# A change to a kernel

A Trainium2 kernel in raw Bass. Each change is traced through the code before it is run; then its result is given, and at the end why.

## The inputs

From the reference program:

~~~python
kernel_name = 'mk_prb_d2_jaxref_r8_e3fe69'
~~~

The reference program's inputs, by name, type and shape:

~~~text
L0_attn_x: float32 [8, 512, 128]
L0_attn_Wqkv: float32 [384, 128]
L0_attn_bqkv: float32 [384]
L0_attn_gq: float32 [128]
L0_attn_gk: float32 [128]
L0_attn_Wout: float32 [128, 128]
L0_attn_bout: float32 [128]
L0_attn_gout: float32 [128]
L0_ffn_weight: float32 [128, 128]
L0_ffn_bias: float32 [128]
L1_attn_key: float32 [256, 2, 128]
L1_attn_value: float32 [256, 2, 128]
L1_attn_mag_q: float32 []
L1_attn_dir_q: float32 [128, 128]
L1_attn_A_q: float32 [8, 128]
L1_attn_B_q: float32 [128, 8]
L1_attn_bias_q: float32 [128]
L1_attn_mag_v: float32 []
L1_attn_dir_v: float32 [128, 128]
L1_attn_A_v: float32 [8, 128]
L1_attn_B_v: float32 [128, 8]
L1_attn_bias_v: float32 [128]
L1_attn_k_w: float32 [128, 128]
L1_attn_k_b: float32 [128]
L1_attn_out_w: float32 [128, 128]
L1_attn_out_b: float32 [128]
L1_ffn_w_gate: float32 [16, 128]
L1_ffn_w1_e: float32 [16, 64, 128]
L1_ffn_w3_e: float32 [16, 64, 128]
L1_ffn_w2_e: float32 [16, 128, 64]
L1_ffn_w1_s: float32 [128, 128]
L1_ffn_w3_s: float32 [128, 128]
L1_ffn_w2_s: float32 [128, 128]
~~~

## The kernel

This version passes the check below. Parts that the changes do not touch are left out, as marked.

~~~python
from contextlib import ExitStack
import numpy as np
import concourse.bass as bass
from concourse import mybir
ALU = mybir.AluOpType
ACT = mybir.ActivationFunctionType
AX_X = mybir.AxisListType.X
F32 = mybir.dt.float32
F32R = mybir.dt.float32r
I32 = mybir.dt.int32
P = 128
NB, L, D = 8, 512, 128
NJ = L // P
NT = NB * NJ
H, HD = 16, 8
# ... lines 16 to 19 left out
NE, EF = 16, 64
NG, EG = 4, NE // 4
TOPG, TOPK = 2, 4
NH = NT // 2
NPAIR = 6
NS = NE * EF // P + 1
FW = NS * P
QKV = 3 * D
QKVG = QKV + NE
# ... lines 29 to 33 left out
SCALE = HD ** -0.5
NSLOT = 2 * NJ
TH = NB // 2
NBIAS = QKV + 2 * D + QKVG
NROOT = 5 * NJ
NPART = (NS - 1) // 2
# ... lines 40 to 42 left out
def build(nc, d, out):
    with ExitStack() as ctx:
        def sb(name, shape, dt=F32):
            return ctx.enter_context(nc.sbuf_tensor(name, shape, dt))
        early = ctx.enter_context(ExitStack())
        def sba(name, shape, dt=F32):
            return early.enter_context(nc.sbuf_tensor(name, shape, dt))
        def bank(name):
            return ctx.enter_context(nc.psum_tensor(name, [P, 512], F32))
        def sem(name):
            return ctx.enter_context(nc.semaphore(name))
        def bc(ap, axis, n):
            ap = ap.unsqueeze(axis)
            shape = list(ap.shape)
            shape[axis] = n
            return ap.to_broadcast(shape)
        def f32(ap):
            return ap.bitcast(F32)
        def after(eng, s, n):
            if isinstance(n, int) and n <= 0:
                return
            eng.wait_ge(s, n)
        x = sb("x", [P, NB, NJ, D])
        ident = sb("ident", [P, P])
        qkv2 = sb("qkv2", [P, NB, NJ, QKVG])
        xT_hi = sb("xT_hi", [P, NB, NJ, P], F32R)
        xT_lo = sb("xT_lo", [P, NB, NJ, P], F32R)
        w1_hi = sb("w1_hi", [P, FW], F32R)
        w1_lo = sb("w1_lo", [P, FW], F32R)
        w3_hi = sb("w3_hi", [P, FW], F32R)
        w3_lo = sb("w3_lo", [P, FW], F32R)
# ... lines 74 to 80 stand in the diff
        rope_a = sba("rope_a", [P, NJ, 2 * D])
        rope_b = sba("rope_b", [P, NJ, 2 * D])
# ... lines 83 to 109 left out
        vu_n = sba("vu_n", [P, 4, 2])
        w_l1 = sba("w_l1", [P, QKVG])
        wl1_hi = sba("wl1_hi", [P, QKVG], F32R)
        wl1_lo = sba("wl1_lo", [P, QKVG], F32R)
# ... lines 114 to 127 left out
        vk_bd = sba("vk_bd", [P, D + H])
        den = sba("den", [P, 2, NJ, H])
# ... lines 130 to 135 stand in the diff
        table = nc.dram_tensor("comb_table", (NE, 2, NJ, TH, P), F32).ap()
        def tiles(b):
            return b[:, :].rearrange("p (j f) -> p j f", j=NJ)
# ... lines 139 to 146 left out
        ld_w3 = sem("ld_w3")
        ld_w2 = sem("ld_w2")
        comb_kept = sem("comb_kept")
# ... lines 150 to 165 left out
        wl1_scaled = sem("wl1_scaled")
        wl1_hi_ready = sem("wl1_hi_ready")
        wl1_ready = sem("wl1_ready")
        w1_hi_ready = sem("w1_hi_ready")
        w1_ready = sem("w1_ready")
        w3_hi_ready = sem("w3_hi_ready")
        w3_ready = sem("w3_ready")
        stats1_ready, stats2_ready = sem("stats1_ready"), sem("stats2_ready")
# ... lines 174 to 177 left out
        LNV, RSQ = 2, 5
# ... lines 179 to 210 left out
        xn2T_hi = sem("xn2T_hi")
        xn2T_lo = sem("xn2T_lo")
# ... lines 213 to 246 stand in the diff
        r_sig = sem("r_sig")
        r_step = sem("r_step")
        comb_ready = sem("comb_ready")
        combT_ps = sem("combT_ps")
        combT_ready = sem("combT_ready")
        g_ps = sem("g_ps")
        u_ps = sem("u_ps")
        sg_ready = sem("sg_ready")
        sgc_ready = sem("sgc_ready")
        hid_ready = sem("hid_ready")
        y_ps = sem("y_ps")
        yT_ready = sem("yT_ready")
        qk_prod = sem("qk_prod")
        qk_red = sem("qk_red")
        s_max = sem("s_max")
        s_sub = sem("s_sub")
        p_ready = sem("p_ready")
        pv_prod = sem("pv_prod")
        pv_red = sem("pv_red")
        p_sum = sem("p_sum")
        att_ready = sem("att_ready")
        attT_ps = sem("attT_ps")
        attT_ready = sem("attT_ready")
        yback_ps = sem("yback_ps")
        fin_ready = sem("fin_ready")
        fin_free = sem("fin_free")
        stored = sem("stored")
        STEPS = NB + 4
# ... lines 275 to 278 left out
        def run(i, k, part):
            c = chunk(i, k)
            if c is not None:
                part(c)
# ... lines 283 to 295 left out
        def pipeline(eng, step, last_step=None):
            for i in range(STEPS - 1):
                step(i)
            (last_step or step)(STEPS - 1)
        def at(i, n):
            return isinstance(i, int) and i == n
        def after_first(i):
            return not isinstance(i, int) or i > 0
        def before_last(i):
# ... lines 305 to 323 stand in the diff
            eng.sem_inc(waited[eng.engine], 1)
        block = ctx.enter_context(nc.Block())
        @block.sync
        def _(sp):
            xv = d["x"].rearrange("b (j p) f -> p b j f", p=P)
            sp.dma_start(x[:, 0], xv[:, 0]).then_inc(ld_x[0], 16)
            sp.dma_start(wqkv[:, :], d["wqkvT"]).then_inc(ld_w0, 16)
            sp.dma_start(rope_c[:, :, 0, :], d["c_cos"]).then_inc(ld_rope, 16)
            sp.dma_start(x[:, 1], xv[:, 1]).then_inc(ld_x[1], 16)
            sp.wait_ge(ld_w0, 48)
# ... lines 334 to 339 stand in the diff
            sp.dma_start(bout2[:, :], d["bout2"].rearrange("(p a) -> p a", a=1)).then_inc(ld_w2, 16)
            sp.sem_inc(fin_free, 2)
            ov = out.rearrange("b (j p) f -> p b j f", p=P)
            def keep_comb(half):
                sp.wait_ge(combT_ready, half + 1)
                settle(sp)
                for k in range(2):
                    for b in range(2):
                        sp.dma_start(table[:, half, :, 2 * k + b, :].rearrange("e j p -> j e p"),
                                     combT[NJ * NE * b:NJ * NE * (b + 1), half, k, :]).then_inc(comb_kept, 16)
            def spread(n, q):
                if n == NSLOT:
                    return
# ... lines 353 to 374 stand in the diff
            keep_comb(0)
# ... lines 376 to 392 stand in the diff
            act.dma_start(wd[:, :], d["w_ffn"]).then_inc(ld_w0, 16)
            act.dma_start(b_sel[:, :], d["c_bsel"]).then_inc(ld_const, 16)
            act.dma_start(ident[:, :], d["c_ident"]).then_inc(ld_const, 16)
# ... lines 396 to 399 left out
            def evac(dst, src, wait, free, signal, count=1):
                act.wait_ge(*wait)
                for f in free:
                    after(act, *f)
                act.activation(dst, src, ACT.Copy).then_inc(signal, count)
# ... lines 405 to 414 left out
            def vu_norm():
                act.wait_ge(vu_norm_ps, 1)
                act.activation(vu_n[:, 0, :], T1[:, 0:2], ACT.Sqrt).then_inc(vu_root, 1)
            def high_part(dst, src, *ready):
                act.wait_ge(*ready[:2])
                act.activation(dst, src, ACT.Copy).then_inc(ready[2], 1)
            def weights_of_step(i):
                if at(i, 2):
                    vu_squares()
                if at(i, 3):
# ... lines 425 to 436 stand in the diff
                                       scale=root[:, 4, k * NJ + j:k * NJ + j + 1])
                return a
            def xn_tiles(c):
                after(act, mx_y, c - 1)
# ... lines 441 to 454 left out
            def qkv_tile(j):
                def part(c):
# ... lines 457 to 463 left out
                    act.activation(v_ext[:, j, 0:D], q[:, 2 * D:QKV], ACT.Copy).then_inc(qkv_act, 1)
# ... lines 465 to 470 left out
                a.then_inc(out_sq, 1)
            def l1_tile(j):
# ... lines 473 to 478 stand in the diff
                act.activation(root[:, 1, :], root[:, 0, :], ACT.Sqrt).then_inc(rooted, 1)
            def step(i):
# ... lines 481 to 493 left out
                run(i, 1, qkv_tile(1))
# ... lines 495 to 504 stand in the diff
                run(i, 2, out_squares)
                run(i, 4, l1_tile(1))
                run_end(i, 4, l1_tile(2))
# ... lines 508 to 521 stand in the diff
                l1_tile(1)(NB - 2)
                act.wait_ge(rsqrt_step, RSQ * (i + 1))
                xn2_tiles(0)(NB - 1)
                xn2_tiles(1)(NB - 1)
# ... lines 526 to 567 stand in the diff
            pool.memset(v_ext[:, :, D:D + H], 1.0).then_inc(ones_set, 1)
            pool.memset(f32(bias2[:, :]), 0.0).then_inc(bias_zeroed, 1)
            at = 0
            for name, w in (("bqkv", QKV), ("bout", D), ("bffn", D)):
                pool.dma_start(b_raw[:, at:at + w], d[name].partition_broadcast(2)).then_inc(ld_bias, 16)
                at += w
            pool.dma_start(b_raw[:, at:at + QKVG], d["bl1"].partition_broadcast(2)).then_inc(ld_bias, 16)
# ... lines 575 to 601 left out
            def rope_add(c):
                after(pool, feat_ready, c)
                after(pool, qfT_ps, c)
                for h in range(2):
                    js = slice(2 * h, 2 * h + 2)
                    pool.wait_ge(qkv_rope, NJ * c + 2 * h + 2)
                    pool.tensor_tensor(rope_ab[:, js].rearrange("p j n f -> p j (n f)"), rope_a[:, js, :],
                                       rope_b[:, js, :], ALU.add).then_inc(rope_sum, 1)
            def residual(c):
# ... lines 611 to 621 stand in the diff
                settle(pool)
                pool.tensor_tensor(prod_qk[:, t % 2], bc(qkv2[:, TH * half + t, j, 0:D], 1, NB),
                                   qkv2[:, :, j, D:2 * D], ALU.mult).then_inc(qk_prod, 1)
            def products_pv(n, j):
                pool.wait_ge(p_ready, n + 1)
                for t in range(TH):
# ... lines 628 to 630 left out
                    pool.tensor_tensor(
                        prod_pv[:, t % 2].rearrange("p (h e) b -> p b h e", e=HD),
                        bc(prob[:, t].rearrange("p h b -> p b h"), 3, HD),
                        qkv2[:, :, j, 2 * D:QKV].rearrange("p b (h e) -> p b h e", e=HD),
                        ALU.mult).then_inc(pv_prod, 1)
# ... lines 636 to 665 stand in the diff
                for j in range(n):
                    t = pe.transpose(bank_[0:rows, j * P:(j + 1) * P], src(j), ident[:, :])
                t.then_inc(signal, 1)
            def mm(o, lhsT, rhs, start, stop):
                return pe.matmul(o, lhsT, rhs, start=start, stop=stop)
# ... lines 671 to 748 left out
            def l1_tile(j):
                def part(c):
# ... lines 751 to 753 left out
                    if at(c, 0) and j == 0:
                        pe.wait_ge(wl1_ready, 1)
                    if isinstance(c, int) and c >= LAST_L1:
                        pe.wait_ge(l1_kept, max(NJ * c + j - 2, NJ * LAST_L1))
                        pe.wait_ge(qkv_act, NT)
                    elif j > 0:
                        pe.wait_ge(l1_kept, NJ * c + j)
                    mm(q[:, 0:QKVG], ones2[:, :], bias_l1, True, False)
                    mm(q[:, 0:QKVG], xT_hi[:, c, j, :], wl1_hi[:, :], False, False)
# ... lines 763 to 768 stand in the diff
                run(i, 2, xd_transposes)
                run_next(i, 5, l1_tile(2))
                run(i, 1, qkv_tile(0))
                run(i, 2, qf_transposes)
                run_next(i, 5, l1_tile(3))
# ... lines 774 to 779 left out
                run(i, 2, attn_transposes(i))
# ... lines 781 to 786 stand in the diff
                    weights_l1()
                if at(i, 2):
                    vu_norm()
# ... lines 790 to 801 stand in the diff
            UB = (T0, T1)
            def down(n, s):
                pe.wait_ge(hid_ready, NS * n + s + 1)
                if s == 0:
                    after(pe, yT_ready, n)
                mm(VK[:, :], w2[:, s, :], hid[:, s % 3, :], s == 0, s == NS - 1).then_inc(y_ps, 1)
# ... lines 808 to 858 stand in the diff
            def stats(k, signal):
                def part(c):
                    if k == 0 and isinstance(c, int):
# ... lines 862 to 866 left out
                    t.then_inc(signal, 1)
                return part
            def ln_values(i):
# ... lines 870 to 878 left out
            def rms_values(i):
                run(i, 1, lambda c: dve.wait_ge(qkv_act, NJ * c + NJ))
                run(i, 2, lambda c: dve.wait_ge(out_sq, c + 1))
                V.tensor_scalar(root[:, 0, 2 * NJ:NROOT], ss[:, :], 1.0 / D, RMS_EPS, ALU.mult, ALU.add)\
                    .then_inc(rms_value, 1)
            def rsqrt(i):
                at = RSQ * i
# ... lines 886 to 938 left out
            def vu_sum():
                dve.wait_ge(vu_ps, 1)
                dve.wait_ge(ld_dora, 160)
                for n in range(2):
                    V.tensor_tensor(w_l1[:, 2 * n * D:(2 * n + 1) * D], dir2[:, n, :], ND0[:, n * D:(n + 1) * D],
                                    ALU.add).then_inc(vu_ready, 1)
# ... lines 945 to 956 left out
            def low_part(dst, src, hi, hi_ready, ready):
                dve.wait_ge(hi_ready, 1)
                V.tensor_tensor(dst, src, f32(hi), ALU.subtract).then_inc(ready, 1)
# ... lines 960 to 1000 left out
            def features(c):
# ... lines 1002 to 1005 left out
            def head_blocks(c):
                dve.wait_ge(vk_ps, c + 1)
                V.tensor_tensor(vk_bd[:, :], VK[:, 0:D + H], headmask[:, :], ALU.mult).then_inc(vk_ready, 1)
            def attention(c):
# ... lines 1010 to 1020 left out
            def projection_scaled(c):
# ... lines 1022 to 1026 left out
            def plus_ffn(c):
                dve.wait_ge(proj_scaled, c + 1)
                dve.wait_ge(ffn_ps, c + 1)
                V.tensor_tensor(l0_sum[:, :, :], l0_sum[:, :, :], tiles(ND1), ALU.add).then_inc(l0_ready, 1)
            def xn2T_lo_part(c):
# ... lines 1032 to 1097 stand in the diff
                r_done[0] += 1
            def routed():
# ... lines 1100 to 1104 left out
            def route_pairs(h):
                dve.wait_ge(r_sig, h + 1)
                s4 = by_group(scores_of(h))
                V.tensor_tensor(pairs[:, :, 0:3], s4[:, :, 0:3], s4[:, :, 1:4], ALU.add)
                V.tensor_tensor(pairs[:, :, 3:5], s4[:, :, 0:2], s4[:, :, 2:4], ALU.add)
                step_of(V.tensor_tensor(pairs[:, :, 5:6], s4[:, :, 0:1], s4[:, :, 3:4], ALU.add))
            def route_groups(h):
                routed()
                if h == 0:
                    V.memset(above[:, :, :, :], 0.0)
                step_of(V.tensor_reduce(gs[:, :], pairs[:, :, :], AX_X, ALU.max))
            def route_above(h):
# ... lines 1117 to 1125 left out
            def route_limits(h):
                routed()
                step_of(V.tensor_reduce(rank[:, :], above[:, :, :, :].rearrange("p t g f -> p (t g) f"), AX_X, ALU.add))
                routed()
                step_of(V.tensor_scalar(limit[:, :], rank[:, :], -3.0, 3.0 * TOPG - 1.0, ALU.mult, ALU.add))
            def route_masked(h):
                routed()
                step_of(V.tensor_tensor(by_group(masked[:, :, :]), by_group(scores_of(h)), bc(limit[:, :], 2, EG),
                                        ALU.min))
            def route_top(h):
                routed()
                for t in range(NH):
                    m = V.max(top[:, t, :], masked[:, t, :])
                step_of(m)
                routed()
                step_of(V.memset(top[:, :, TOPK:8], NONE))
            def route_chosen(h, part):
                if part == 0:
                    routed()
                for t in range(NH // 2 * part, NH // 2 * part + NH // 2):
                    m = V.match_replace(chosen[:, t, :], top[:, t, :], masked[:, t, :], MARK)
                if part == 1:
                    step_of(m)
            def route_weights(h):
                routed()
                step_of(V.scalar_tensor_tensor(wsel[:, :, :], chosen[:, :, :], MARK, scores_of(h), ALU.is_equal,
                                               ALU.mult))
            def route_sums(h):
                routed()
                step_of(V.tensor_reduce(wsum[:, 0, :], wsel[:, :, :], AX_X, ALU.add))
            def route_parts(h):
                routed()
                step_of(V.tensor_scalar(wsum[:, 1, :], wsum[:, 0, :], ROUTE_EPS, None, ALU.add))
                routed()
                step_of(V.reciprocal(wsum[:, 2, :], wsum[:, 1, :]))
            def route_comb(h):
# ... lines 1162 to 1186 stand in the diff
                    dve.wait_ge(sg_ready, NS * n + s + 1)
                    if s % 2 == 0:
                        dve.wait_ge(ld_cw[s // 2], 32 * (n + 1))
                    V.tensor_tensor(sgc[:, k, :], SB[k][:, :], cw[:, s // 2, s % 2, :], ALU.mult)\
                        .then_inc(sgc_ready, 1)
            def hidden(n, s, k):
                if s < NS - 1:
                    dve.wait_ge(sgc_ready, (NS - 1) * n + s + 1)
                else:
                    dve.wait_ge(sg_ready, NS * n + s + 1)
                dve.wait_ge(u_ps, NS * n + s + 1)
                after(dve, y_ps, NS * n + s - 2)
# ... lines 1199 to 1232 stand in the diff
    angle = np.outer(np.arange(L, dtype=f), inv_freq).astype(f).astype(np.float64)
    lay = lambda a: np.ascontiguousarray(np.tile(a, (1, H)).reshape(NJ, P, D).transpose(1, 0, 2)).astype(f)
    cos = np.repeat(np.cos(angle), 2, axis=1)
    sin = np.stack([-np.sin(angle), np.sin(angle)], axis=-1).reshape(L, HD)
    hs = np.kron(np.eye(H), np.ones((HD, 1))).astype(f)
# ... lines 1238 to 1276 left out
~~~

## The check

Each version is built for the chip and then run in the instruction-level simulator with its race detector on. The run must end, and the outputs must be finite and agree with the reference within bounds. A version can fail by a data race, a semaphore race, a deadlock, NaN or inf, wrong values, a read of memory that it has not written, or a refusal by the build. The simulator fills memory that was never written with NaN and refuses most reads of bytes that still belong to an earlier tile. The race detector takes semaphore waits and drains, with what follows from them, as order. Queue order serves between TensorE's matmuls and transposes, except in the row-tile case below; on another engine it does not order a compute instruction's write after an earlier compute instruction's read, whatever the distance. It also counts as data races, when nothing orders them, two engines on one PSUM bank and 32-partition quadrant, reads included; two matmuls from different row tiles of one tiling mode into one bank and quadrant; and two Pool instructions in which different Q7 cores both read or both write the same 16 partitions, the cores being counted from each operand's start partition. A wait on an engine's compute instruction covers its earlier compute instructions. Most reads of SBUF or PSUM bytes last written under another tensor's name are refused, padding included.

## Change 1, to the kernel above

~~~diff
--- before.py
+++ after.py
@@ -74,7 +74,6 @@
         w2 = sb("w2", [P, NS, D])
         wout2 = sb("wout2", [P, D])
         bout2 = sb("bout2", [P, 1])
-        wraw = sb("wraw", [P, FW])
         rope_c = sba("rope_c", [P, NJ, 2, D])
         rope_s = sba("rope_s", [P, NJ, 2, D])
         wqkv = sba("wqkv", [P, QKV])
@@ -130,6 +129,8 @@
         attn = sba("attn", [P, NJ, D])
         attnT = sba("attnT", [P, NJ, P])
         l0_sum = sba("l0_sum", [P, NJ, D])
+        wraw = sba("wraw", [P, FW])
+        w3raw = sba("w3raw", [P, FW])
         T0, T1, Q0, Q1, VK, ND0, ND1, Q2 = (
             bank(n) for n in ("T0", "T1", "Q0", "Q1", "VK", "ND0", "ND1", "Q2"))
         QB = (Q0, Q1)
@@ -213,34 +214,30 @@
         l1_ps = sem("l1_ps")
         l1_kept = sem("l1_kept")
         early.close()
-        routing = ctx.enter_context(ExitStack())
-        def sbr(name, shape, dt=F32):
-            return routing.enter_context(nc.sbuf_tensor(name, shape, dt))
-        sc = sbr("sc", [P, NT, NE])
-        pairs = sbr("pairs", [P, NH * NG, NPAIR])
-        gs = sbr("gs", [P, NH * NG])
-        above = sbr("above", [P, NH, NG, NG])
-        rank = sbr("rank", [P, NH * NG])
-        limit = sbr("limit", [P, NH * NG])
-        masked = sbr("masked", [P, NH, NE])
-        top = sbr("top", [P, NH, 8])
-        chosen = sbr("chosen", [P, NH, NE])
-        wsel = sbr("wsel", [P, NH, NE])
-        wsum = sbr("wsum", [P, 3, NH])
-        comb = sbr("comb", [P, NT, NE])
-        routing.close()
+        sc = sb("sc", [P, NT, NE])
+        pairs = sb("pairs", [P, NH * NG, NPAIR])
+        gs = sb("gs", [P, NH * NG])
+        above = sb("above", [P, NH, NG, NG])
+        rank = sb("rank", [P, NH * NG])
+        limit = sb("limit", [P, NH * NG])
+        masked = sb("masked", [P, NH, NE])
+        top = sb("top", [P, NH, 8])
+        chosen = sb("chosen", [P, NH, NE])
+        wsel = sb("wsel", [P, NH, NE])
+        wsum = sb("wsum", [P, 3, NH])
+        comb = sb("comb", [P, NT, NE])
+        combT = sb("combT", [P, 2, 2, P])
+        cw = sb("cw", [P, NPART, 2, TH * P])
+        prod_qk = sb("prod_qk", [P, 2, NB, D])
         prod_pv = sb("prod_pv", [P, 2, D, NB])
         psum_p = sb("psum_p", [P, 2, TH, H])
         att = sb("att", [P, TH, D])
         attT = sb("attT", [P, TH, P])
-        yT = sb("yT", [P, TH, P])
+        yT = sb("yT", [P, 2, TH, P])
         fin = sb("fin", [P, 2, TH, D])
         sg = sb("sg", [P, 512])
         sgc = sb("sgc", [P, 2, 512])
         hid = sb("hid", [P, 3, 512])
-        cw = sb("cw", [P, NPART, 2, TH * P])
-        combT = sb("combT", [P, 2, 2, P])
-        prod_qk = sb("prod_qk", [P, 2, NB, D])
         scr = sb("scr", [P, 2, TH, H, NB])
         smax = sb("smax", [P, TH, H])
         prob = sb("prob", [P, TH, H, NB])
@@ -305,19 +302,19 @@
             return not isinstance(i, int) or i < STEPS - 1
         def upto(c):
             return min(c, NB) if isinstance(c, int) else c
-        def slots(eng, slot):
-            for n in range(NSLOT):
-                slot(n, n // 2, n % 2)
         SB = (ND0, ND1)
-        COMB_AT = 1
+        NSLICE = NSLOT * NS
+        BASE = (5, 14, 23, 31, 40, 48, 57, 65)
+        LAST = BASE[NSLOT - 1] + 15
+        COMB_AT = BASE[0] + 15
         def comb_bank(h):
             return (T0, Q2)[h]
-        def side(half, s):
-            return (half + s) % 2
-        def follow(n, j, half):
-            if isinstance(n, int) and n == NSLOT - 1:
-                return None
-            return (j, 1) if half == 0 else (j + 1, 0)
+        def side(n, s):
+            return (n + s) % 2
+        def place(n):
+            return n % NJ, n // NJ
+        def units(k):
+            return [(u, k - BASE[u]) for u in range(NSLOT)]
         def blocks(t):
             return t[:, :, :].rearrange("p j (g f) -> p (j g) f", f=MXB)
         def settle(eng):
@@ -334,6 +331,8 @@
             sp.dma_start(x[:, 2:NB], xv[:, 2:NB]).then_inc(ld_x[2], 16)
             sp.dma_start(wraw[:, 0:FW - P], d["w1T"]).then_inc(ld_w1, 16)
             sp.dma_start(wraw[:, FW - P:FW], d["w1sT"]).then_inc(ld_w1, 16)
+            sp.dma_start(w3raw[:, 0:FW - P], d["w3T"]).then_inc(ld_w3, 16)
+            sp.dma_start(w3raw[:, FW - P:FW], d["w3sT"]).then_inc(ld_w3, 16)
             sp.dma_start(w2[:, 0:NS - 1, :], d["w2T"].rearrange("(s p) h -> p s h", p=P)).then_inc(ld_w2, 16)
             sp.dma_start(w2[:, NS - 1, :], d["w2sT"]).then_inc(ld_w2, 16)
             sp.dma_start(wout2[:, :], d["wout2T"]).then_inc(ld_w2, 16)
@@ -353,22 +352,26 @@
                 after(sp, sgc_ready, (NS - 1) * (n - 1) + 2 * q + 2)
                 settle(sp)
                 for r in range(2):
-                    src = table[4 * q + r:4 * q + r + 3:2, n % 2, n // 2].rearrange("s b p -> s (b p)")
+                    j, half = place(n)
+                    src = table[4 * q + r:4 * q + r + 3:2, half, j].rearrange("s b p -> s (b p)")
                     sp.dma_start(cw[64 * r:64 * r + 64, q], src.partition_broadcast(64)).then_inc(ld_cw[q], 16)
-            def slot(n, j, half):
+            def slot(n):
+                if n == NJ - 1:
+                    keep_comb(1)
+                    sp.wait_ge(comb_kept, 128)
                 spread(n + 1, 0)
+                if n > 1:
+                    store(n - 2)
                 spread(n + 1, 1)
-                if n > 0:
-                    store(n - 1)
                 spread(n + 1, 2)
-                if n > 0:
-                    stored_of(n - 1)
+                if n > 1:
+                    stored_of(n - 2)
                 spread(n + 1, 3)
             def store(n):
                 sp.wait_ge(fin_ready, n + 1)
                 settle(sp)
-                half = n % 2
-                sp.dma_start(ov[:, TH * half:TH * half + TH, n // 2, :], fin[:, half]).then_inc(stored, 16)
+                j, half = place(n)
+                sp.dma_start(ov[:, TH * half:TH * half + TH, j, :], fin[:, n % 2]).then_inc(stored, 16)
             def stored_of(n):
                 sp.wait_ge(stored, 16 * n + 16)
                 sp.sem_inc(fin_free, 1)
@@ -376,17 +379,17 @@
             sp.wait_ge(comb_kept, 64)
             for q in range(NPART):
                 spread(0, q)
-            keep_comb(1)
-            sp.wait_ge(comb_kept, 128)
-            slots(sp, slot)
-            store(NSLOT - 1)
-            stored_of(NSLOT - 1)
+            for n in range(NSLOT):
+                slot(n)
+            for n in range(NSLOT - 2, NSLOT):
+                store(n)
+                stored_of(n)
         def exp_of(act):
-            def run(n, half):
+            def run(n):
                 act.wait_ge(s_sub, n + 1)
                 after(act, pv_prod, TH * n)
                 after(act, p_sum, 2 * n)
-                act.activation(prob[:, :, :, :], scr[:, half], ACT.Exp, scale=SCALE).then_inc(p_ready, 1)
+                act.activation(prob[:, :, :, :], scr[:, n % 2], ACT.Exp, scale=SCALE).then_inc(p_ready, 1)
             return run
         @block.scalar
         def _(act):
@@ -425,12 +428,10 @@
                     vu_norm()
                 if at(i, 4):
                     high_part(wl1_hi[:, :], w_l1[:, :], wl1_scaled, 1, wl1_hi_ready)
-                if at(i, STEPS - 3):
+                if at(i, 2):
                     high_part(w1_hi[:, :], wraw[:, :], ld_w1, 32, w1_hi_ready)
-            def load_w3():
-                act.wait_ge(w1_ready, 1)
-                act.dma_start(wraw[:, 0:FW - P], d["w3T"]).then_inc(ld_w3, 16)
-                act.dma_start(wraw[:, FW - P:FW], d["w3sT"]).then_inc(ld_w3, 16)
+                if at(i, 3):
+                    high_part(w3_hi[:, :], w3raw[:, :], ld_w3, 32, w3_hi_ready)
             def normalise_tiles(dst, src, k, which):
                 for j in which:
                     a = act.activation(dst[:, j, :], src[:, j, :], ACT.Identity, bias=shift[:, k, j:j + 1],
@@ -473,6 +474,12 @@
                 def part(c):
                     evac(qkv2[:, c, j, :], l1_bank(c, j)[:, 0:QKVG], (l1_ps, NJ * c + j + 1), [], l1_kept)
                 return part
+            def sigmoid(h):
+                act.wait_ge(l1_kept, NH * (h + 1))
+                b = slice(TH * h, TH * h + TH)
+                act.activation(sc[:, NH * h:NH * h + NH, :],
+                               qkv2[:, b, :, QKV:QKVG].rearrange("p b j e -> p (b j) e"),
+                               ACT.Sigmoid).then_inc(r_sig, 1)
             def norms_rooted(i):
                 act.wait_ge(ln_value, LNV * (i + 1))
                 act.wait_ge(rms_value, i + 1)
@@ -495,10 +502,12 @@
                 if i > 0:
                     run(i, 0, xn_tiles)
                 run(i, 4, xn2T_hi_evac)
+                if at(i, STEPS - 3):
+                    sigmoid(0)
+                    act.activation(vu_n[:, 0, :], vu_n[:, 0, :], ACT.Sqrt)
                 run(i, 1, qkv_tile(2))
                 run(i, 2, attnT_evac)
                 if i == STEPS - 2:
-                    high_part(w3_hi[:, :], wraw[:, :], ld_w3, 32, w3_hi_ready)
                     return
                 run(i, 1, qkv_tile(3))
                 run(i, 4, l1_tile(0))
@@ -508,14 +517,10 @@
                 run_end(i, 4, l1_tile(3))
                 if at(i, 1):
                     evac(wdT[:, :], ND1[:, 0:P], (wdT_ps, 1), [], wdT_ready)
-                if at(i, STEPS - 3):
-                    load_w3()
-            def sigmoid(h):
-                act.wait_ge(l1_kept, NH * (h + 1))
-                b = slice(TH * h, TH * h + TH)
-                act.activation(sc[:, NH * h:NH * h + NH, :],
-                               qkv2[:, b, :, QKV:QKVG].rearrange("p b j e -> p (b j) e"),
-                               ACT.Sigmoid).then_inc(r_sig, 1)
+            def combT_evac(h):
+                act.wait_ge(combT_ps, h + 1)
+                act.activation(combT[:, h], comb_bank(h)[:, 0:2 * P].rearrange("p (k f) -> p k f", k=2), ACT.Copy)\
+                    .then_inc(combT_ready, 1)
             def last_step(i):
                 norms_rooted(i)
                 l1_tile(0)(NB - 2)
@@ -526,42 +531,45 @@
                 l1_tile(2)(NB - 2)
                 l1_tile(3)(NB - 2)
                 xn2T_hi_evac(NB - 1)
-                sigmoid(0)
-                for j in range(NJ):
-                    l1_tile(j)(NB - 1)
+                l1_tile(0)(NB - 1)
+                l1_tile(1)(NB - 1)
+                combT_evac(0)
+                l1_tile(2)(NB - 1)
+                l1_tile(3)(NB - 1)
             weights_l0()
             pipeline(act, step, last_step)
             sigmoid(1)
             exp_done = exp_of(act)
-            def combT_evac(h):
-                act.wait_ge(combT_ps, h + 1)
-                act.activation(combT[:, h], comb_bank(h)[:, 0:2 * P].rearrange("p (k f) -> p k f", k=2), ACT.Copy)\
-                    .then_inc(combT_ready, 1)
-            combT_evac(0)
-            def slot(n, j, half):
-                for s in range(NS):
-                    act.wait_ge(g_ps, NS * n + s + 1)
-                    if s >= 2:
-                        act.wait_ge(sgc_ready, (NS - 1) * n + s - 1)
-                    else:
-                        after(act, hid_ready, NS * n + s - 1)
-                    gated = SB[side(half, s)] if s < NS - 1 else sg
-                    act.activation(gated[:, :], QB[side(half, s)][:, :], ACT.Silu).then_inc(sg_ready, 1)
-                    if n == 0 and s == COMB_AT:
-                        combT_evac(1)
-                    if s == 1:
-                        exp_done(n, half)
-                        yT_evac(n)
-                    if s == 8:
-                        evac(attT[:, :, :], tiles(Q2), (attT_ps, n + 1), [], attT_ready)
+            def gate(n, s):
+                act.wait_ge(g_ps, NS * n + s + 1)
+                if s >= 2:
+                    act.wait_ge(sgc_ready, (NS - 1) * n + s - 1)
+                else:
+                    after(act, hid_ready, NS * n + s - 1)
+                gated = SB[side(n, s)] if s < NS - 1 else sg
+                act.activation(gated[:, :], QB[side(n, s)][:, :], ACT.Silu).then_inc(sg_ready, 1)
+            def attT_evac(u):
+                evac(attT[:, :, :], tiles(Q2), (attT_ps, u + 1), [(yback_ps, u)], attT_ready)
             def yT_evac(n):
-                if isinstance(n, int) and n == 0:
+                if n == 0:
                     return
                 act.wait_ge(y_ps, NS * n)
-                act.activation(yT[:, :, :], tiles(VK), ACT.Identity, bias=bout2[:, 0:1]).then_inc(yT_ready, 1)
+                after(act, yback_ps, n - 2)
+                act.activation(yT[:, (n - 1) % 2], tiles(VK), ACT.Identity, bias=bout2[:, 0:1]).then_inc(yT_ready, 1)
             act.wait_ge(ld_w2, 64)
-            slots(act, slot)
-            yT_evac(NSLOT)
+            for k in range(LAST):
+                n, s = divmod(k, NS)
+                if k < NSLICE:
+                    gate(n, s)
+                for u, p in units(k):
+                    if p == 1:
+                        exp_done(u)
+                    if p == 8:
+                        attT_evac(u)
+                if k == COMB_AT:
+                    combT_evac(1)
+                if s == 1 and n <= NSLOT:
+                    yT_evac(n)
         @block.gpsimd
         def _(pool):
             pool.memset(ones_raw[:, :], 1.0).then_inc(ones_set, 1)
@@ -611,11 +619,18 @@
                 pool.wait_ge(l0_ready, c + 1)
                 settle(pool)
                 pool.tensor_tensor(x[:, c], x[:, c], l0_sum[:, :, :], ALU.add).then_inc(x1_ready, 1)
+            def low_part(dst, src, hi, hi_ready, ready):
+                pool.wait_ge(hi_ready, 1)
+                pool.tensor_tensor(dst, src, f32(hi), ALU.subtract).then_inc(ready, 1)
             def step(i):
                 run(i, 1, mx_over_scale)
                 run(i, 3, residual)
                 run(i, 1, mx_round)
                 run(i, 1, rope_add)
+                if i == 2:
+                    low_part(w1_lo[:, :], wraw[:, :], w1_hi[:, :], w1_hi_ready, w1_ready)
+                if i == 3:
+                    low_part(w3_lo[:, :], w3raw[:, :], w3_hi[:, :], w3_hi_ready, w3_ready)
             pipeline(pool, step)
             def product_qk(n, t, j, half):
                 after(pool, qk_red, TH * n + t - 1)
@@ -636,30 +651,29 @@
             pool.wait_ge(l1_kept, NT)
             for t in range(TH):
                 product_qk(0, t, 0, 0)
-            pool.wait_ge(comb_ready, 2)
             def normalise(n):
                 pool.wait_ge(p_sum, 2 * n + 2)
                 pool.wait_ge(pv_red, TH * n + TH)
                 heads = lambda a: a[:, :, :].rearrange("p t (h e) -> p t h e", e=HD)
                 pool.tensor_tensor(heads(att), heads(att), bc(psum_p[:, 1], 3, HD), ALU.mult)\
                     .then_inc(att_ready, 1)
-            def less_max(n, half):
+            def less_max(n):
                 pool.wait_ge(s_max, n + 1)
-                pool.tensor_tensor(scr[:, half], scr[:, half], bc(smax[:, :, :], 3, NB), ALU.subtract)\
+                pool.tensor_tensor(scr[:, n % 2], scr[:, n % 2], bc(smax[:, :, :], 3, NB), ALU.subtract)\
                     .then_inc(s_sub, 1)
-            def slot(n, j, half):
-                nxt = follow(n, j, half)
+            def unit(n):
                 def next_qk(t):
-                    if nxt is not None:
-                        product_qk(n + 1, t, *nxt)
+                    if n + 1 < NSLOT:
+                        product_qk(n + 1, t, *place(n + 1))
                 next_qk(0)
-                less_max(n, half)
+                less_max(n)
                 next_qk(1)
-                products_pv(n, j)
+                products_pv(n, n % NJ)
                 next_qk(2)
                 next_qk(3)
                 normalise(n)
-            slots(pool, slot)
+            for n in range(NSLOT):
+                unit(n)
         @block.tensor
         def _(pe):
             def transposes(bank_, src, n=NJ, rows=P, signal=None):
@@ -763,6 +777,10 @@
                     mm(q[:, 0:QKVG], xT_hi[:, c, j, :], wl1_lo[:, :], False, False)
                     mm(q[:, 0:QKVG], xT_lo[:, c, j, :], wl1_hi[:, :], False, True).then_inc(l1_ps, 1)
                 return part
+            def comb_transposes(h):
+                pe.wait_ge(comb_ready, h + 1)
+                transposes(comb_bank(h), lambda k: comb[:, NH * h + 2 * NJ * k:NH * h + 2 * NJ * (k + 1), :]
+                           .rearrange("p t e -> p (t e)"), n=2, signal=combT_ps)
             def step(i):
                 run(i, 1, xn_transposes)
                 run(i, 3, ffn_product)
@@ -781,6 +799,8 @@
                 run(i, 4, l1_tile(0))
                 run(i, 2, output_product)
                 run(i, 4, l1_tile(1))
+                if at(i, STEPS - 1):
+                    comb_transposes(0)
                 run_end(i, 4, l1_tile(2))
                 run_end(i, 4, l1_tile(3))
                 if at(i, 1):
@@ -790,12 +810,8 @@
             weights_l0()
             pipeline(pe, step)
             pe.wait_ge(xn2T_lo, NB)
-            def comb_transposes(h):
-                pe.wait_ge(comb_ready, h + 1)
-                transposes(comb_bank(h), lambda k: comb[:, NH * h + 2 * NJ * k:NH * h + 2 * NJ * (k + 1), :]
-                           .rearrange("p t e -> p (t e)"), n=2, signal=combT_ps)
-            comb_transposes(0)
             pe.wait_ge(combT_ready, 1)
+            pe.wait_ge(l1_kept, NT)
             pe.wait_ge(w1_ready, 1)
             pe.wait_ge(w3_ready, 1)
             pe.wait_ge(ld_w2, 64)
@@ -808,51 +824,48 @@
             def down_two_before(n, s):
                 if s >= 2:
                     down(n, s - 2)
-                elif not (isinstance(n, int) and n == 0):
-                    if s == 1:
-                        attention_projection(n - 1)
+                elif n > 0:
                     down(n - 1, NS - 2 + s)
             def attention_transposes(n):
                 pe.wait_ge(att_ready, n + 1)
                 after(pe, fin_ready, n)
                 transposes(Q2, lambda t: att[:, t, :], signal=attT_ps)
-            def attention_projection(n):
+            def output_back(n):
+                pe.wait_ge(yT_ready, n + 1)
                 pe.wait_ge(attT_ready, n + 1)
-                mm(VK[:, :], wout2[:, :], attT[:, :, :].rearrange("p t f -> p (t f)"), False, False)
-            def output_transposes(n):
-                if isinstance(n, int) and n == 0:
-                    return
-                pe.wait_ge(yT_ready, n)
-                pe.wait_ge(attT_ready, n)
-                transposes(Q2, lambda t: yT[:, t, :], signal=yback_ps)
-            def slot(n, j, half):
+                for t in range(TH):
+                    pe.matmul(Q2[:, t * P:(t + 1) * P], yT[:, n % 2, t, :], ident[:, :], is_transpose=True, start=True,
+                              stop=False)
+                    m = mm(Q2[:, t * P:(t + 1) * P], attT[:, t, :], wout2[:, :], False, True)
+                m.then_inc(yback_ps, 1)
+            def gate_and_up(n, s):
+                j, half = place(n)
                 hi = xT_hi[:, TH * half:TH * half + TH, j, :]
                 lo = xT_lo[:, TH * half:TH * half + TH, j, :]
-                for s in range(NS):
-                    w = slice(s * P, (s + 1) * P)
-                    after(pe, sg_ready, NS * n + s - 1)
-                    g = QB[side(half, s)]
-                    mm(g[:, :], w1_hi[:, w], hi, True, False)
-                    mm(g[:, :], w1_hi[:, w], lo, False, False)
-                    mm(g[:, :], w1_lo[:, w], hi, False, True).then_inc(g_ps, 1)
-                    after(pe, hid_ready, NS * n + s - 1)
-                    u = UB[side(half, s)]
-                    mm(u[:, :], w3_hi[:, w], hi, True, False)
-                    mm(u[:, :], w3_hi[:, w], lo, False, False)
-                    mm(u[:, :], w3_lo[:, w], hi, False, True).then_inc(u_ps, 1)
+                w = slice(s * P, (s + 1) * P)
+                after(pe, sg_ready, NS * n + s - 1)
+                g = QB[side(n, s)]
+                mm(g[:, :], w1_hi[:, w], hi, True, False)
+                mm(g[:, :], w1_hi[:, w], lo, False, False)
+                mm(g[:, :], w1_lo[:, w], hi, False, True).then_inc(g_ps, 1)
+                after(pe, hid_ready, NS * n + s - 1)
+                u = UB[side(n, s)]
+                mm(u[:, :], w3_hi[:, w], hi, True, False)
+                mm(u[:, :], w3_hi[:, w], lo, False, False)
+                mm(u[:, :], w3_lo[:, w], hi, False, True).then_inc(u_ps, 1)
+            for k in range(LAST):
+                n, s = divmod(k, NS)
+                if k < NSLICE:
+                    gate_and_up(n, s)
+                if k < NSLICE + 2:
                     down_two_before(n, s)
-                    if n == 0 and s == COMB_AT:
-                        comb_transposes(1)
-                    if s == 3:
-                        output_transposes(n)
-                    if s == NS - 1:
-                        if n == 0:
-                            pe.wait_ge(combT_ready, 2)
-                        attention_transposes(n)
-            slots(pe, slot)
-            for s in range(2):
-                down_two_before(NSLOT, s)
-            output_transposes(NSLOT)
+                for u, p in units(k):
+                    if p == 11:
+                        output_back(u)
+                    if p == 8:
+                        attention_transposes(u)
+                if k == COMB_AT:
+                    comb_transposes(1)
         @block.vector
         def _(dve):
             V = nc.vector
@@ -1032,66 +1045,6 @@
                 dve.wait_ge(xn2T_hi, c + 1)
                 V.tensor_tensor(xT_lo[:, c], tiles(T1), f32(xT_hi[:, c]), ALU.subtract)\
                     .then_inc(xn2T_lo, 1)
-            def step(i):
-                run(i, 1, mx_maxima)
-                rsqrt(i)
-                if i == 0:
-                    rope_table(1)
-                    rope_table(0)
-                if at(i, STEPS - 1):
-                    low_part(w3_lo[:, :], wraw[:, :], w3_hi[:, :], w3_hi_ready, w3_ready)
-                run(i, 2, features)
-                run(i, 3, projection_scaled)
-                if at(i, 3):
-                    vu_scaled(k_l0)
-                run(i, 1, mx_scales)
-                if at(i, 4):
-                    dve.wait_ge(wl1_scaled, 1)
-                    low_part(wl1_lo[:, :], w_l1[:, :], wl1_hi[:, :], wl1_hi_ready, wl1_ready)
-                run(i, 2, head_blocks)
-                run(i, 3, plus_ffn)
-                if at(i, STEPS - 3):
-                    low_part(w1_lo[:, :], wraw[:, :], w1_hi[:, :], w1_hi_ready, w1_ready)
-                run(i, 1, rope_tile(0))
-                run(i, 1, rope_tile(1))
-                run(i, 1, mx_magic)
-                run(i, 2, attention)
-                run(i, 1, rope_tile(2))
-                run(i, 1, rope_tile(3))
-                run(i, 4, xn2T_lo_part)
-                run(i, -1, stats(0, stats1_ready))
-                run(i, 3, stats(1, stats2_ready))
-                if before_last(i):
-                    ln_values(i)
-                    rms_values(i)
-                if at(i, 1):
-                    vu_sum()
-            def scores(n, t, half):
-                u = TH * n + t
-                dve.wait_ge(qk_prod, u + 1)
-                if t == 0:
-                    after(dve, p_ready, n - 1)
-                V.tensor_reduce(scr[:, half, t].rearrange("p h b -> p b h"), prod_qk[:, t % 2].rearrange("p b (h e) -> p b h e", e=HD), AX_X,
-                                ALU.add).then_inc(qk_red, 1)
-            def row_max(n, half):
-                dve.wait_ge(qk_red, TH * n + TH)
-                V.tensor_reduce(smax[:, :, :], scr[:, half], AX_X, ALU.max)\
-                    .then_inc(s_max, 1)
-            def values(n, t):
-                u = TH * n + t
-                dve.wait_ge(pv_prod, u + 1)
-                if t == 0:
-                    after(dve, attT_ps, n)
-                V.tensor_reduce(att[:, t], prod_pv[:, t % 2], AX_X, ALU.add)\
-                    .then_inc(pv_red, 1)
-            def sum_of_p(n):
-                dve.wait_ge(p_ready, n + 1)
-                after(dve, att_ready, n)
-                V.tensor_reduce(psum_p[:, 0], prob[:, :, :, :], AX_X, ALU.add)\
-                    .then_inc(p_sum, 1)
-            def over_sum(n):
-                dve.wait_ge(p_sum, 2 * n + 1)
-                V.reciprocal(psum_p[:, 1], psum_p[:, 0]).then_inc(p_sum, 1)
             r_done = [0]
             def step_of(ins):
                 ins.then_inc(r_step, 1)
@@ -1162,25 +1115,80 @@
                 routed()
                 V.tensor_tensor(comb[:, NH * h:NH * h + NH, :], wsel[:, :, :], bc(wsum[:, 2, :], 2, NE), ALU.mult)\
                     .then_inc(comb_ready, 1)
+            def step(i):
+                run(i, 1, mx_maxima)
+                rsqrt(i)
+                if i == 0:
+                    rope_table(1)
+                    rope_table(0)
+                run(i, 2, features)
+                run(i, 3, projection_scaled)
+                if at(i, 3):
+                    vu_scaled(k_l0)
+                run(i, 1, mx_scales)
+                if at(i, 4):
+                    dve.wait_ge(wl1_scaled, 1)
+                    low_part(wl1_lo[:, :], w_l1[:, :], wl1_hi[:, :], wl1_hi_ready, wl1_ready)
+                run(i, 2, head_blocks)
+                run(i, 3, plus_ffn)
+                if at(i, STEPS - 2):
+                    route_chosen(0, 0)
+                if at(i, STEPS - 1):
+                    route_chosen(0, 1)
+                    route_weights(0)
+                    route_sums(0)
+                    route_parts(0)
+                    route_comb(0)
+                run(i, 1, rope_tile(0))
+                run(i, 1, rope_tile(1))
+                run(i, 1, mx_magic)
+                run(i, 2, attention)
+                run(i, 1, rope_tile(2))
+                run(i, 1, rope_tile(3))
+                run(i, 4, xn2T_lo_part)
+                run(i, -1, stats(0, stats1_ready))
+                run(i, 3, stats(1, stats2_ready))
+                if before_last(i):
+                    ln_values(i)
+                if at(i, STEPS - 3):
+                    route_pairs(0)
+                    route_groups(0)
+                    route_above(0)
+                    route_limits(0)
+                if before_last(i):
+                    rms_values(i)
+                if at(i, STEPS - 3):
+                    route_masked(0)
+                    route_top(0)
+                if at(i, 1):
+                    vu_sum()
+            def scores(n, t):
+                u = TH * n + t
+                dve.wait_ge(qk_prod, u + 1)
+                if t == 0:
+                    after(dve, p_ready, n - 1)
+                V.tensor_reduce(scr[:, n % 2, t].rearrange("p h b -> p b h"), prod_qk[:, t % 2].rearrange("p b (h e) -> p b h e", e=HD), AX_X,
+                                ALU.add).then_inc(qk_red, 1)
+            def row_max(n):
+                dve.wait_ge(qk_red, TH * n + TH)
+                V.tensor_reduce(smax[:, :, :], scr[:, n % 2], AX_X, ALU.max)\
+                    .then_inc(s_max, 1)
+            def values(n, t):
+                u = TH * n + t
+                dve.wait_ge(pv_prod, u + 1)
+                if t == 0:
+                    after(dve, attT_ps, n)
+                V.tensor_reduce(att[:, t], prod_pv[:, t % 2], AX_X, ALU.add)\
+                    .then_inc(pv_red, 1)
+            def sum_of_p(n):
+                dve.wait_ge(p_ready, n + 1)
+                after(dve, att_ready, n)
+                V.tensor_reduce(psum_p[:, 0], prob[:, :, :, :], AX_X, ALU.add)\
+                    .then_inc(p_sum, 1)
+            def over_sum(n):
+                dve.wait_ge(p_sum, 2 * n + 1)
+                V.reciprocal(psum_p[:, 1], psum_p[:, 0]).then_inc(p_sum, 1)
             pipeline(dve, step)
-            for h in range(2):
-                route_pairs(h)
-                route_groups(h)
-                route_above(h)
-                route_limits(h)
-                route_masked(h)
-                route_top(h)
-                route_chosen(h, 0)
-                route_chosen(h, 1)
-                route_weights(h)
-                route_sums(h)
-                route_parts(h)
-                route_comb(h)
-                if h == 0:
-                    scores(0, 0, 0)
-                    scores(0, 1, 0)
-            scores(0, 2, 0)
-            scores(0, 3, 0)
             UB = (T0, T1)
             def weighted(n, s, k):
                 if s < NS - 1:
@@ -1199,34 +1207,58 @@
                 src = sgc[:, k, :] if s < NS - 1 else sg[:, :]
                 V.tensor_tensor(hid[:, s % 3, :], UB[k][:, :], src, ALU.mult)\
                     .then_inc(hid_ready, 1)
-            def residual(n, j, half):
+            def residual(n):
+                j, half = place(n)
                 dve.wait_ge(yback_ps, n + 1)
                 dve.wait_ge(fin_free, n + 1)
-                V.tensor_tensor(fin[:, half], x[:, TH * half:TH * half + TH, j, :], tiles(Q2), ALU.add)\
+                V.tensor_tensor(fin[:, n % 2], x[:, TH * half:TH * half + TH, j, :], tiles(Q2), ALU.add)\
                     .then_inc(fin_ready, 1)
-            def slot(n, j, half):
-                first = isinstance(n, int) and n == 0
-                nxt = follow(n, j, half)
-                before = (n - 1, j, 0) if half else (n - 1, j - 1, 1)
-                for s in range(NS):
-                    if s == 2:
-                        if nxt is not None:
-                            scores(n + 1, 1, nxt[1])
-                        sum_of_p(n)
-                    weighted(n, s, side(half, s))
-                    if s == 0:
-                        row_max(n, half)
-                    if s in (1, 7, 8) and nxt is not None:
-                        scores(n + 1, {1: 0, 7: 2, 8: 3}[s], nxt[1])
-                    if s == 3:
-                        over_sum(n)
-                    if 3 <= s < 3 + TH:
-                        values(n, s - 3)
-                    if s == 4 and not first:
-                        residual(*before)
-                    hidden(n, s, side(half, s))
-            slots(dve, slot)
-            residual(NSLOT - 1, NJ - 1, 1)
+            def attention_of(u, p):
+                first = (-4, -3, -2, -1) if u == 0 else (-8, -7, -2, -1)
+                if p in first:
+                    scores(u, first.index(p))
+                if p == 0:
+                    row_max(u)
+                if p == 2:
+                    sum_of_p(u)
+                if p == 3:
+                    over_sum(u)
+                if 3 <= p < 3 + TH:
+                    values(u, p - 3)
+                if p == 13:
+                    residual(u)
+            def route_second(k):
+                if k == 0:
+                    route_pairs(1)
+                if k == 1:
+                    route_groups(1)
+                if k == 2:
+                    route_above(1)
+                if k == 3:
+                    route_limits(1)
+                if k == 4:
+                    route_masked(1)
+                if k == 5:
+                    route_top(1)
+                if k in (9, 11):
+                    route_chosen(1, (9, 11).index(k))
+                if k == 13:
+                    route_weights(1)
+                if k == 14:
+                    route_sums(1)
+                if k == 15:
+                    route_parts(1)
+                if k == 16:
+                    route_comb(1)
+            for k in range(LAST):
+                n, s = divmod(k, NS)
+                if k < NSLICE:
+                    weighted(n, s, side(n, s))
+                for u, p in units(k):
+                    attention_of(u, p)
+                route_second(k)
+                if k < NSLICE:
+                    hidden(n, s, side(n, s))
 def constants():
     f = np.float32
     inv_freq = (1.0 / f(10000.0) ** (np.arange(0, HD, 2, dtype=f) / f(HD))).astype(f)
~~~

### Trace

1. The hunks, in order.
 - `wraw` moves into `early`; `w3raw` is added there.
 - The routing tensors lose their own stack. `combT`, `cw` and `prod_qk` move up, and `yT` is doubled.
 - The slot helpers become `BASE`, `place`, `units`, with `COMB_AT = BASE[0] + 15`.
 - SP loads `w3raw`. `keep_comb(1)` moves to slot 3, stores lag by two, and `fin` is indexed by `n % 2`.
 - ACT: weights are split at steps 2 and 3, `sigmoid(0)` and a spare Sqrt run at step 9, `combT_evac(0)` runs in the last step, and a flat loop follows.
 - Pool: `low_part` moves here, and units replace slots.
 - PE: `comb_transposes(0)` runs in step 11. `output_back` accumulates into Q2. The flat loop runs k = 0..79.
 - DVE: the first routing half moves into steps 9 to 11, and the second is spread over k = 0..16.

2. Constants: NS = 9, NSLOT = 8, NSLICE = 72, LAST = 65 + 15 = 80, COMB_AT = 20, STEPS = 12, TH = 4.

3. Weights. ACT's `high_part` waits `ld_w1` 32 and `ld_w3` 32, and two DMAs of 16 feed each. Pool's `low_part` waits the hi semaphores, and PE waits `w1_ready` and `w3_ready`. Pool may write SBUF, and the operands are SBUF. Could Pool later overwrite `wraw` bytes it has read itself? Later Pool signals such as `x1_ready` and `rope_sum` feed the other engines, and Pool then waits `l1_kept` NT, so that read is covered.

4. Overlay. `early` begins with rope_c at bytes 0 to 4096, rope_s to 8192, wqkv to 9728 and rope_a to 13824. `sc` through `comb` take 11200 bytes, `combT` ends at 13248 and `cw` at 29632. Does `sigmoid(0)` at step 9 write `sc` over rope_c while DVE may still read it? Stage 1 ends at step 8. The waits in `norms_rooted` on DVE's values sit after the rope tiles, so the overlay is ordered there.

5. `cw` is written by DMA once `comb_kept` reaches 64, which follows `combT_evac(0)`. That evacuation no longer has to follow PE's `l1_tile(2)` and `l1_tile(3)` of chunk 7, which read `wl1_hi`, `wl1_lo`, `ones2` and `bias_l1`. Whether any of these lies below byte 29632 depends on lines 83 to 109, which are left out. The question stays open and carries no weight alone.

6. First routing half. ACT's `sigmoid(0)` waits `l1_kept` 16. DVE's `route_pairs(0)` waits `r_sig` 1 after `ln_values(9)`. `route_comb(0)` precedes `xn2T_lo_part(7)` in step 11. PE transposes into T0 after `comb_ready` 1, and ACT evacuates between l1 tiles 1 and 2. No cycle shows in these printed waits.

7. Spare Sqrt on `vu_n`: ACT wrote those bytes under that name at step 3, and step 9 writes nothing of the new tensors above 9152. It reads written memory.

8. Buffers of two. `residual(3)` at k = 44 needs `fin_free` 4, thus `stored_of(1)` in SP slot 3, behind `spread(4, 2)`, which waits `sgc_ready` 30, reached at k = 32. `residual(7)` needs 2 + 6 = 8, supplied by slot 7's `stored_of(5)`. `yT` has `after(act, yback_ps, n - 2)`. No deadlock is found.

9. `output_back`: the fp32 transpose starts each 128-column piece and the matmul adds with start False. Each `start=True` clears the bank's bits, but the earlier piece is already complete. The Trainium skill's PSUM page says an fp32 transpose does set the bits, so the add takes effect. The operands also match: `attT.T @ wout2` is the transpose of the old product.

10. Bank Q2 has three PE writers in the flat loop: `attention_transposes(u)` at p = 8, `output_back(u)` at p = 11 and `comb_transposes(1)` at k = 20. For u = 0 these fall at k = 13 and 16, with `residual(0)` reading Q2 on DVE at k = 18.
 Does PE at k = 20 overwrite Q2 before that read? `comb_ready` 2 comes from k = 16, too early. But `after(pe, hid_ready, NS * n + s - 1)` at k = 20 asks for 19, which is `hidden` of k = 18, issued after `residual(0)`. That closes it.

11. The next writer of Q2 is `attention_transposes(1)`, at BASE[1] + 8 = 14 + 8 = 22. Between them ACT reads Q2 in `combT_evac(1)` at k = 20, after `gate` of k = 20. The old code had `pe.wait_ge(combT_ready, 2)` before the first `attention_transposes`, and the diff removes it. PE's remaining explicit wait is `pe.wait_ge(combT_ready, 1)`, for half 0.

12. Does another wait cover that ACT read? PE at k = 22 (n = 2, s = 4) waits `sg_ready` 21, which is the Silu of k = 20. In ACT's loop, `gate(n, s)` comes first and `combT_evac(1)` after it, so 21 can be met before the evacuation. The first ACT signal after the evacuation is `sg_ready` 22, which PE asks for only at k = 23.
 - `hid_ready` 21 is `hidden` of k = 20, and DVE there has waited `sg_ready` 21 only.
 - `down` of slice 20 adds no later wait; `yT_ready` is asked only at s = 0.

13. Inside `attention_transposes(1)`: `att_ready` 2 and `fin_ready` 1. `att_ready` 2 is Pool's `normalise(1)`, which needs `p_sum` 4 (DVE k = 17) and `pv_red` 8 (k = 20). `p_ready` 2 is ACT at k = 15. Pool's next product, `product_qk(2, 3)`, needs `qk_red` 10, DVE at k = 16. `fin_ready` 1 is k = 18. SP reads `combT_ready` 2 only in slot 3, and no `ld_cw` needed by k = 20 depends on that. `attT_evac(1)` comes after the transposes. None of these chains passes the ACT read.

14. So PE's transposes into Q2 and ACT's read of Q2's first 256 columns share bank and quadrants with no order. The PSUM page of the Trainium skill calls a TensorE write beside a ScalarE read of one bank and quadrant a collision, different columns included.

15. Weighing. Weight preparation, the rope overlay, store counts and accumulation close. The `cw` overlay is undecided on the printed lines. The missing edge between `combT_evac(1)` and `attention_transposes(1)` holds on every schedule as an absence of order, so the race detector should report it even if timing keeps the two apart. The forecast is a data race on Q2.

Verdict before the run: it fails with a data race (chance of passing: 7 in 100).

### Result

The version failed with a data race.

~~~text
PsumBankConflict: PSUM bank conflict (core 0): PE WRITE(Q2) and the earlier Activation READ(Q2) both use PSUM bank 7, partitions 0-31, and nothing orders them: the earlier instruction is Activation instruction #322 and engine PE is only synchronized with Activation instructions through #321.
Prior Instruction I-796 : ACT Activation wait:S[combT_ps]>=2 out=[dt.float32@combT_set+256:[[512, 128], [1, 256]]] in=[dt.float32@Q2_set:[[512, 128], [1, 256]], 0, 1, 0] func=ActivationFunctionType.Copy  update:S[combT_ready]++1
Current Instruction I-2439 :  PE Matmult wait:S[fin_ready]>=1 out=[dt.float32@Q2_set:[[512, 128], [1, 128]]] in=[dt.float32@ident_set:[[128, 128], [1, 128]], dt.float32@att_set:[[512, 128], [1, 128]]] start_tensor_calc=True stop_tensor_calc=True is_transpose=True tile_size=(128, 128) tile_position=(0, 0) 
~~~

## Trying a fix

Steps 11 and 12 found this fault. Activation #322 is `combT_evac(1)` reading Q2; PE, covered through #321, the Silu of k = 20, writes Q2 in `attention_transposes(1)`. A repair must make PE wait for `combT_ready` 2 before those transposes, the first write after the read.

~~~diff
--- before.py
+++ after.py
@@ -830,4 +830,6 @@
                 pe.wait_ge(att_ready, n + 1)
                 after(pe, fin_ready, n)
+                if n == 1:
+                    pe.wait_ge(combT_ready, 2)
                 transposes(Q2, lambda t: att[:, t, :], signal=attT_ps)
             def output_back(n):
~~~

The wait falls at k = 22 and orders ACT's read before PE's write; later Q2 writes follow in PE order. ACT needs only `combT_ps` 2, which PE raises at k = 20, so no cycle arises. The remaining risk is a fault the race hid: the late stores, the `yT` and `fin` counts, or the sums in `output_back`. Recounting the printed waits finds none, so a pass is likely. Chance of passing: 88 in 100.

The patched version passed the check.

The run confirms the cause: with the wait in `attention_transposes` the check passes. The patch cures the fault and takes back only the removal of this wait, which it restores one unit later; PE gives up only running past the evacuation. The forecast's "ACT needs only `combT_ps` 2" is too narrow: in ACT's order `gate` of k = 20 comes first, with `g_ps` 21 and `sgc_ready` 17; both are reached before PE's new wait, so still no cycle arises. The try's "must" is too strict: a wait there for `sg_ready` 22, the Silu that ACT issues after the evacuation, would cover the read too. The patched version was not run on a chip.

## Why change 1 failed

The rule that decides: a wait on an ACT compute instruction covers the ACT compute instructions up to the one whose signal it counts, and none issued later. PE and ACT on one PSUM bank and quadrant need an order from waits, direct or through another engine. Before the change, `pe.wait_ge(combT_ready, 2)` stood before the first attention transposes and supplied it.

The Trainium skill's PSUM page makes a TensorE write beside a ScalarE read there a hardware error, and colliding reads mostly return wrong data. Whether the two would overlap in time on a chip was not run.

The trace in hindsight. The forecast of a data race on Q2 was right, and steps 11 to 14 decided it: the removed wait, the evacuation issued after the counted Silu, and the chains that miss it. Recounted, the k of those steps hold.

Step 5 left the `cw` overlay open because lines 83 to 109 are not printed, and step 4 leans on the place of `norms_rooted` in a partly left-out `step`. The patched version touches neither and passed, so these doubts drew no objection in the simulator. Step 10's closure for `residual(0)` stands: no extra wait was added there.

To carry over. When a change moves the accesses to a PSUM bank or drops a wait, find what orders each evacuation before the bank's next writer, directly or through other engines, and compare the semaphore values demanded with the issue place of the evacuation: a count reached by an instruction issued before it does not cover it.
